# Residual, second layer norm and transpose/split hand-off at the head of the expert phase, regrouped into whole-stage loops

A Trainium2 kernel in raw Bass, reviewed for correctness before it was run.

## The reference

~~~python
import numpy as np
import jax
import jax.numpy as jnp
def _softmax(x, axis=-1):
    return jax.nn.softmax(x, axis=axis)
def _gelu(x):
    return jax.nn.gelu(x, approximate=True)
def _silu(x):
    return jax.nn.silu(x)
def _sigmoid(x):
    return jax.nn.sigmoid(x)
def _layernorm(x, axis=-1, eps=1e-05):
    m = jnp.mean(x, axis=axis, keepdims=True)
    v = jnp.var(x, axis=axis, keepdims=True)
    return (x - m) / jnp.sqrt(v + eps)
def _scatter_add(tgt, idx, src, axis=0):
    return tgt.at[idx].add(src)
def _segment_sum(src, seg, n):
    return jax.ops.segment_sum(src, seg, n)
kernel_name = 'mk_gnn_ffn_d1_gnn_r32_f297f7'
def setup_inputs(seed: int=0):
    np.random.seed(seed)
    _w = jnp.asarray
    def _rec_inputs():
        import jax
        import jax.numpy as jnp
        _gk = jax.random.key(seed)
        x = -8.776e-05 + 1 * jax.random.normal(jax.random.fold_in(_gk, 1), (625, 256), jnp.float32)
        src = jax.random.randint(jax.random.fold_in(_gk, 2), (20000,), 0, 625, jnp.int32)
        dst = jnp.minimum((625 * jax.random.uniform(jax.random.fold_in(_gk, 3), (20000,)) ** 2.0).astype(jnp.int32), 19999)
        _o = jnp.argsort(dst, stable=True)
        src = src[_o]
        dst = dst[_o]
        edge_attr_256 = 2.93046e-05 + 1.00006 * jax.random.normal(jax.random.fold_in(_gk, 11), (20000, 256), jnp.float32)
        return (x, src, dst, edge_attr_256)
    x, src, dst, edge_attr_256 = _rec_inputs()
    def _L0_gnn_setup():
        import jax, jax.numpy as jnp
        import numpy as np
        N = 625
        E = 10000
        F = 256
        EPS = 1e-05
        def _bn(h, gamma, beta):
            mu = h.mean(axis=0)
            var = h.var(axis=0)
            return (h - mu) * jax.lax.rsqrt(var + EPS) * gamma + beta
        key = jax.random.key(seed)
        ks = jax.random.split(key, 8)
        s = 0.02
        inp = {'x': jax.random.normal(ks[0], (N, F), jnp.float32), 'edge_index': jax.random.randint(ks[1], (2, E), 0, N), 'edge_attr': jax.random.normal(ks[2], (E, F), jnp.float32), 'W1f': jax.random.normal(ks[3], (3 * F, F), jnp.float32) * s, 'b1f': jnp.zeros((F,), jnp.float32), 'W2f': jax.random.normal(ks[4], (F, F), jnp.float32) * s, 'b2f': jnp.zeros((F,), jnp.float32), 'W1m': jax.random.normal(ks[5], (3 * F, F), jnp.float32) * s, 'b1m': jnp.zeros((F,), jnp.float32), 'W2m': jax.random.normal(ks[6], (F, F), jnp.float32) * s, 'b2m': jnp.zeros((F,), jnp.float32), 'g_int': jnp.ones((F,), jnp.float32), 'beta_int': jnp.zeros((F,), jnp.float32), 'g_bn': jnp.ones((F,), jnp.float32), 'beta_bn': jnp.zeros((F,), jnp.float32)}
        return inp
    _L0_gnn_all = _L0_gnn_setup()
    _L0_gnn_in = {k: v for k, v in _L0_gnn_all.items() if k in ('W1f', 'b1f', 'W2f', 'b2f', 'W1m', 'b1m', 'W2m', 'b2m', 'g_int', 'beta_int', 'g_bn', 'beta_bn')}
    del _L0_gnn_all
    def _L0_ffn_setup():
        import jax, jax.numpy as jnp
        import numpy as np
        D_MODEL = 256
        EXPERT_DIM = 512
        NUM_EXPERTS = 8
        TOP_K = 2
        SEQ_LEN = 64
        BATCH = 2
        key = jax.random.key(seed)
        ks = jax.random.split(key, 8)
        s = 0.02
        x = jax.random.normal(ks[0], (SEQ_LEN, BATCH, D_MODEL), dtype=jnp.float32)
        Wg = jax.random.normal(ks[1], (D_MODEL, NUM_EXPERTS), dtype=jnp.float32) * s
        bg = jax.random.normal(ks[2], (NUM_EXPERTS,), dtype=jnp.float32) * s
        bias = jnp.zeros((NUM_EXPERTS,), dtype=jnp.float32)
        W1 = jax.random.normal(ks[3], (NUM_EXPERTS, D_MODEL, EXPERT_DIM), dtype=jnp.float32) * s
        b1 = jax.random.normal(ks[4], (NUM_EXPERTS, EXPERT_DIM), dtype=jnp.float32) * s
        W2 = jax.random.normal(ks[5], (NUM_EXPERTS, EXPERT_DIM, D_MODEL), dtype=jnp.float32) * s
        b2 = jax.random.normal(ks[6], (NUM_EXPERTS, D_MODEL), dtype=jnp.float32) * s
        return {'x': x, 'Wg': Wg, 'bg': bg, 'bias': bias, 'W1': W1, 'b1': b1, 'W2': W2, 'b2': b2}
    _L0_ffn_all = _L0_ffn_setup()
    _L0_ffn_in = {k: v for k, v in _L0_ffn_all.items() if k in ('Wg', 'bg', 'bias', 'W1', 'b1', 'W2', 'b2')}
    del _L0_ffn_all
    return {'x': x, 'src': src, 'dst': dst, 'edge_attr_256': edge_attr_256, 'L0_gnn_W1f': _L0_gnn_in['W1f'], 'L0_gnn_b1f': _L0_gnn_in['b1f'], 'L0_gnn_W2f': _L0_gnn_in['W2f'], 'L0_gnn_b2f': _L0_gnn_in['b2f'], 'L0_gnn_W1m': _L0_gnn_in['W1m'], 'L0_gnn_b1m': _L0_gnn_in['b1m'], 'L0_gnn_W2m': _L0_gnn_in['W2m'], 'L0_gnn_b2m': _L0_gnn_in['b2m'], 'L0_gnn_g_int': _L0_gnn_in['g_int'], 'L0_gnn_beta_int': _L0_gnn_in['beta_int'], 'L0_gnn_g_bn': _L0_gnn_in['g_bn'], 'L0_gnn_beta_bn': _L0_gnn_in['beta_bn'], 'L0_ffn_Wg': _L0_ffn_in['Wg'], 'L0_ffn_bg': _L0_ffn_in['bg'], 'L0_ffn_bias': _L0_ffn_in['bias'], 'L0_ffn_W1': _L0_ffn_in['W1'], 'L0_ffn_b1': _L0_ffn_in['b1'], 'L0_ffn_W2': _L0_ffn_in['W2'], 'L0_ffn_b2': _L0_ffn_in['b2']}
def reference(x, src, dst, edge_attr_256, L0_gnn_W1f, L0_gnn_b1f, L0_gnn_W2f, L0_gnn_b2f, L0_gnn_W1m, L0_gnn_b1m, L0_gnn_W2m, L0_gnn_b2m, L0_gnn_g_int, L0_gnn_beta_int, L0_gnn_g_bn, L0_gnn_beta_bn, L0_ffn_Wg, L0_ffn_bg, L0_ffn_bias, L0_ffn_W1, L0_ffn_b1, L0_ffn_W2, L0_ffn_b2):
    import jax
    import jax.numpy as jnp
    def _L0_gnn_ref(x, edge_index, edge_attr, W1f, b1f, W2f, b2f, W1m, b1m, W2m, b2m, g_int, beta_int, g_bn, beta_bn):
        import jax, jax.numpy as jnp
        import numpy as np
        N = 625
        E = 10000
        F = 256
        EPS = 1e-05
        def _bn(h, gamma, beta):
            mu = h.mean(axis=0)
            var = h.var(axis=0)
            return (h - mu) * jax.lax.rsqrt(var + EPS) * gamma + beta
        src = edge_index[0]
        dst = edge_index[1]
        h = jnp.concatenate([x[dst], x[src], edge_attr], axis=1)
        gate = jax.nn.sigmoid(_bn(jax.nn.silu(h @ W1f + b1f) @ W2f + b2f, g_int, beta_int))
        msg = gate * (jax.nn.silu(h @ W1m + b1m) @ W2m + b2m)
        agg = jax.ops.segment_sum(msg, dst, num_segments=N)
        return jax.nn.relu(x + _bn(agg, g_bn, beta_bn))
    def _L0_ffn_ref(x, Wg, bg, bias, W1, b1, W2, b2):
        import jax, jax.numpy as jnp
        import numpy as np
        D_MODEL = 256
        EXPERT_DIM = 512
        NUM_EXPERTS = 8
        TOP_K = 2
        SEQ_LEN = 64
        BATCH = 2
        x_flat = x.reshape(-1, D_MODEL)
        gate_logits = x_flat @ Wg + bg + bias
        topk_vals, topk_idx = jax.lax.top_k(gate_logits, TOP_K)
        topk_w = jax.nn.softmax(topk_vals, axis=-1)
        combine = (jax.nn.one_hot(topk_idx, NUM_EXPERTS, dtype=x.dtype) * topk_w[..., None]).sum(axis=1)
        h = jax.nn.relu(jnp.einsum('td,edh->teh', x_flat, W1) + b1)
        y = jnp.einsum('teh,ehd->ted', h, W2) + b2
        out = jnp.einsum('ted,te->td', y, combine)
        return out.reshape(x.shape)
    edge_index = jnp.stack([src, dst])
    x = x + _L0_gnn_ref(_layernorm(x, axis=-1), edge_index, edge_attr_256, L0_gnn_W1f, L0_gnn_b1f, L0_gnn_W2f, L0_gnn_b2f, L0_gnn_W1m, L0_gnn_b1m, L0_gnn_W2m, L0_gnn_b2m, L0_gnn_g_int, L0_gnn_beta_int, L0_gnn_g_bn, L0_gnn_beta_bn)
    x = x + _L0_ffn_ref(_layernorm(x, axis=-1)[None], L0_ffn_Wg, L0_ffn_bg, L0_ffn_bias, L0_ffn_W1, L0_ffn_b1, L0_ffn_W2, L0_ffn_b2)[0]
    return x
_drawn_inputs = setup_inputs
def setup_inputs(seed=0):
    import zlib
    import numpy as np
    out = dict(_drawn_inputs(seed))
    spreads = {'L0_gnn_b1f': (0.0, 0.8),
     'L0_gnn_b2f': (0.0, 2.0),
     'L0_gnn_b1m': (0.0, 0.1),
     'L0_gnn_b2m': (0.0, 0.1),
     'L0_gnn_g_int': (1.0, 0.6),
     'L0_gnn_beta_int': (0.0, 0.8),
     'L0_gnn_g_bn': (1.0, 0.2),
     'L0_gnn_beta_bn': (0.0, 0.1),
     'L0_ffn_bias': (0.0, 0.288)}
    factors = {'L0_ffn_bg': 6.391, 'L0_ffn_b1': 23.648, 'L0_ffn_b2': 6.786}
    for name, (base, spread) in spreads.items():
        noise = np.random.default_rng([zlib.crc32(name.encode()), seed]).standard_normal(out[name].shape)
        drawn = base * np.exp(spread * noise) if base else spread * noise
        out[name] = jnp.asarray(drawn.astype(out[name].dtype))
    for name, factor in factors.items():
        out[name] = (out[name] * factor).astype(out[name].dtype)
    return out
~~~

## The kernel before

This version passed the check below.

Parts that the change does not touch are left out, as marked.

~~~python
from contextlib import ExitStack
import concourse.bass as bass
from concourse import mybir
F32 = mybir.dt.float32
F32R = mybir.dt.float32r
I32 = mybir.dt.int32
ALU = mybir.AluOpType
ACT = mybir.ActivationFunctionType
AX_X = mybir.AxisListType.X
P = 128
def gnn_moe(nc, x, src, dst, edge_attr, W1f, b1f, W2f, b2f, W1m, b1m, W2m, b2m,
            g_int, beta_int, g_bn, beta_bn, Wg, bg, bias, W1, b1, W2, b2, out):
    N, F = x.shape
    E = edge_attr.shape[0]
    NE, _, H = W1.shape
    TP = 125
    TP16 = TP // 16 * 16
    NT = N // TP
    T = 4
    G = T * TP
    NG = E // G
    NQUAD = NG // 4
    KF = F // P
    KH = H // P
    F2 = 2 * F
    C = F2 // P
    EPS = 1e-5
    assert N == NT * TP and E == NG * G and NG % 4 == 0 and F == KF * P and F2 <= 512
    NPAD = N + N % 2
    HALF = [(0, 314), (314, NPAD)]
    PASSES = ((0, 0), (0, 1), (1, 0))
    table_dst = nc.dram_tensor("table_dst", (N, F2), F32, kind="Internal").ap()
    table_src = nc.dram_tensor("table_src", (N, F2), F32, kind="Internal").ap()
    z_gate = nc.dram_tensor("z_gate", (NG, P, KF, G), F32, kind="Internal").ap()
    h_val = nc.dram_tensor("h_val", (NG, P, KF, G), F32, kind="Internal").ap()
# ... lines 36 to 45 left out
    with whole:
        def sb(stack, name, shape, dt=F32, side="left"):
            return stack.enter_context(nc.sbuf_tensor(name, shape, dt, side=side))
        def ps(stack, name, shape, dt=F32):
            return stack.enter_context(nc.psum_tensor(name, shape, dt))
        def sems(stack, *names):
            return [stack.enter_context(nc.semaphore(n)) for n in names]
# ... lines 53 to 102 left out
        with ExitStack() as s:
# ... lines 104 to 117 left out
            with nc.Block(no_gpsimd_drain=True) as block:
                @block.sync
                def _(sp):
                    sp.dma_start(x_sb[:], x_v).then_inc(x_in, 16)
                    for b, w in enumerate((W1f, W1m)):
                        sp.dma_start(w1ab[:, :, :, b * F:(b + 1) * F], w[0:2 * F, :].rearrange(
# ... lines 124 to 147 left out
                def _(pool):
# ... lines 149 to 151 left out
                    nc.gpsimd.affine_select(out=ident[:], in_=ident[:], compare_op=ALU.not_equal, fill=1.0,
                                            base=0, pattern=[[-1, P]], channel_multiplier=1).then_inc(ident_ok, 1)
                    for b in range(2):
                        pool.wait_ge(idx_in[b], 32)
                        gather_dst(pool, b)
                @block.vector
                def _(dve):
                    dve.wait_ge(x_in, 16)
                    for t in range(NT):
                        nc.vector.bn_stats(ln_stats[:, t, :], x_sb[:, t, :]).then_inc(dve_done, 1)
                    for t in range(NT):
                        dve.wait_ge(dve_done, t + 1)
                        nc.vector.bn_aggr(ln_mv[:, t, :], ln_stats[:, t, :]).then_inc(dve_done, 1)
                    dve.wait_ge(dve_done, 2 * NT)
                    nc.vector.tensor_scalar(ln_std[:], ln_mv[:, :, 1], EPS, None, ALU.add).then_inc(dve_done, 1)
                    dve.wait_ge(std_ok, 1)
                    nc.vector.reciprocal(ln_std[:], ln_std[:]).then_inc(dve_done, 1)
                    dve.wait_ge(dve_done, 2 * NT + 2)
                    for t in range(NT):
                        nc.vector.tensor_scalar(xln[:, t, :], x_sb[:, t, :], ln_mv[:, t, 0:1], ln_std[:, t:t + 1],
                                                ALU.subtract, ALU.mult).then_inc(xln_ok, 1)
                    def weights_lo(a):
                        dve.wait_ge(wab_hi, a + 1)
                        nc.vector.tensor_tensor(w1ab_hl[1][:, a], w1ab[:, a], w1ab_hl[0][:, a],
                                                ALU.subtract).then_inc(wab_lo, 1)
                    weights_lo(0)
                    for t in range(NT):
                        dve.wait_ge(xT_hi, t + 1)
                        nc.vector.tensor_tensor(xT_hl[1][:, :, t * TP:(t + 1) * TP], p_xT[t % 4],
                                                xT_hl[0][:, :, t * TP:(t + 1) * TP], ALU.subtract).then_inc(xT_lo, 1)
                    weights_lo(1)
                    dve.wait_ge(b_in, 32)
# ... lines 184 to 186 left out
                    dve.wait_ge(w1_split, 1)
                    nc.vector.tensor_tensor(w1_hl[1][:], w1raw[:], w1_hl[0][:], ALU.subtract).then_inc(w1_split, 1)
                    dve.wait_ge(w2_split, 1)
                    nc.vector.tensor_tensor(w2g_hl[1][:], w2raw[:, 0:KF], w2g_hl[0][:],
                                            ALU.subtract).then_inc(w2_split, 1)
                    nc.vector.tensor_tensor(w2v_hl[1][:], w2raw[:, KF:C], w2v_hl[0][:],
                                            ALU.subtract).then_inc(w2_split, 1)
                @block.scalar
                def _(act):
                    act.wait_ge(dve_done, 2 * NT + 1)
                    nc.scalar.activation(ln_std[:], ln_std[:], ACT.Sqrt).then_inc(std_ok, 1)
                    act.wait_ge(w_in, 32)
                    nc.scalar.copy(w1ab_hl[0][:, 0], w1ab[:, 0]).then_inc(wab_hi, 1)
                    for t in range(NT):
                        act.wait_ge(xT_psum, t + 1)
                        nc.scalar.copy(xT_hl[0][:, :, t * TP:(t + 1) * TP], p_xT[t % 4]).then_inc(xT_hi, 1)
                    nc.scalar.copy(w1ab_hl[0][:, 1], w1ab[:, 1]).then_inc(wab_hi, 1)
                    act.wait_ge(w_in2, 64)
                    nc.scalar.copy(w1_hl[0][:], w1raw[:]).then_inc(w1_split, 1)
                    nc.scalar.copy(w2g_hl[0][:], w2raw[:, 0:KF])
                    nc.scalar.copy(w2v_hl[0][:], w2raw[:, KF:C]).then_inc(w2_split, 1)
                    act.wait_ge(ident_ok, 1)
                    nc.scalar.activation(warm[:], warm[:], ACT.Silu)
                    for t in range(NT):
                        act.wait_ge(row_psum, NT + t + 1)
                        nc.scalar.copy(rows[1][:, t, :], p_row[(NT + t) % 4]).then_inc(src_ok, 1)
                @block.tensor
                def _(pe):
# ... lines 215 to 252 left out
        def hidden_hi(act, i, b):
            act.wait_ge(hv_in[b], 16 * i + 16)
            nc.scalar.copy(hvT_hl[b % 2][0][:], hv[b][:]).then_inc(hv_hi, 1)
        def split_hidden(pool, g, b):
            pool.wait_ge(hv_hi, g + 1)
            nc.gpsimd.tensor_tensor(hvT_hl[b % 2][1][:], hv[b][:], hvT_hl[b % 2][0][:],
                                    ALU.subtract).then_inc(hv_lo, 1)
        def groups(eng, step):
            for b in range(4):
# ... lines 262 to 267 left out
        with ExitStack() as s:
# ... lines 269 to 283 left out
            with nc.Block(no_gpsimd_drain=True) as block:
# ... lines 285 to 339 left out
                def _(act):
                    def ea_hi(g):
                        for k in range(KF):
                            act.wait_ge(eaT_psum, KF * g + k + 1)
                            nc.scalar.copy(eaT_hl[0][:, k, :], p_eaT[k][:, 0:G]).then_inc(eaT_hi, 1)
                    def copy_gates(g, first=False):
                        for j in range(KF):
                            act.wait_ge(zg_psum, KF * g + j + 1)
                            if not first:
                                act.wait_ge(zg_stored, 16 * g)
                                act.wait_ge(zg_stats, KF * g)
                            nc.scalar.copy(zg_st[:, j, :], p_z[j][:, 0:G]).then_inc(zg_copied, 1)
                    def step(i, b, first=False, last=False):
                        g = 4 * i + b
# ... lines 354 to 377 left out
                def _(dve):
                    def ea_lo(g):
                        for k in range(KF):
                            dve.wait_ge(eaT_hi, KF * g + k + 1)
                            nc.vector.tensor_tensor(eaT_hl[1][:, k, :], p_eaT[k][:, 0:G], eaT_hl[0][:, k, :],
                                                    ALU.subtract).then_inc(eaT_lo, 1)
                    def gate_statistics(g):
                        for j in range(KF):
# ... lines 386 to 395 left out
                    def step(i, b, first=False, last=False):
# ... lines 397 to 406 left out
                        for k in range(KF):
                            dve.wait_ge(silu_ok, KF * g + k + 1)
                            nc.vector.tensor_tensor(h_hl[b % 2][1][:, k, :], h_full[k][:], h_hl[b % 2][0][:, k, :],
                                                    ALU.subtract).then_inc(h_lo_ok, 1)
                        if first and b == 0:
                            dve.wait_ge(dst_in, 16)
# ... lines 413 to 415 left out
                        if first and b == 3:
                            dve.wait_ge(counted, 2 * NT + 3)
                            nc.vector.tensor_tensor(active_col[:], count[:, 0:NT], count[:, 1:NT + 1],
                                                    ALU.subtract).then_inc(active_ok, 1)
                    ea_lo(0)
                    groups(dve, step)
# ... lines 422 to 495 left out
        with ExitStack() as s:
# ... lines 497 to 511 left out
            with nc.Block(no_gpsimd_drain=True) as block:
# ... lines 513 to 526 left out
                def _(pool):
                    nc.gpsimd.iota(node_id[:], pattern=[[1, N]], base=0, channel_multiplier=0,
                                   allow_small_or_imprecise_dtypes=True).then_inc(ids_ok, 1)
                    def step(i, b, first=False, last=False):
                        if not (last and b >= 2):
                            split_hidden(pool, 4 * i + b + 2, (b + 2) % 4)
                        if last and b >= 2:
                            e = b - 2
                            pool.wait_ge(w1e_hi, e + 1)
                            nc.gpsimd.tensor_tensor(w1e[e][1][:], raw1[e][:], w1e[e][0][:],
                                                    ALU.subtract).then_inc(w1e_lo, 1)
                            pool.wait_ge(w2e_hi, e + 1)
                            nc.gpsimd.tensor_tensor(w2e[e][1][:], raw2[e][:], w2e[e][0][:],
                                                    ALU.subtract).then_inc(w2e_lo, 1)
                    groups(pool, step)
                @block.scalar
                def _(act):
# ... lines 544 to 549 left out
                    def step(i, b, first=False, last=False):
# ... lines 551 to 554 left out
                        for j in range(KF):
                            act.wait_ge(msg_psum, KF * g + j + 1)
                            nc.scalar.copy(msg[:, 0, :, j * P:(j + 1) * P], p_msg[j][0:TP]).then_inc(msg_hi, 1)
                        if not (last and b == 3):
                            sigmoid(i + (b == 3), (b + 1) % 4)
                        if last:
                            act.wait_ge(raw_in[b // 2], 32)
                            if b % 2 == 0:
                                nc.scalar.copy(w1e[b // 2][0][:], raw1[b // 2][:]).then_inc(w1e_hi, 1)
                            else:
                                nc.scalar.copy(w2e[b // 2][0][:], raw2[b // 2][:]).then_inc(w2e_hi, 1)
                    act.wait_ge(chain, 2)
                    nc.scalar.activation(tmp[:, 0, :], tmp[:, 0, :], ACT.Sqrt).then_inc(std2_ok, 1)
                    act.wait_ge(bn_ok, 1)
                    sigmoid(0, 0)
                    groups(act, step)
                    act.wait_ge(summed, 1)
                    nc.scalar.copy(agg[:, 0:2, :], p_agg[0][:]).then_inc(agg_ok, 1)
                @block.vector
                def _(dve):
# ... lines 575 to 577 left out
                    dve.wait_ge(chain, 1)
                    nc.vector.tensor_scalar(tmp[:, 0, :], mv[:, :, 1], EPS, None, ALU.add).then_inc(chain, 1)
                    nc.vector.memset(zeros[:], 0.0).then_inc(zero_ok, 1)
                    dve.wait_ge(zero_ok, 1)
                    nc.vector.tensor_copy(zeros_r[:], zeros[:]).then_inc(zero_ok, 1)
                    dve.wait_ge(std2_ok, 1)
                    nc.vector.reciprocal(tmp[:, 1, :], tmp[:, 0, :]).then_inc(chain, 1)
                    dve.wait_ge(chain, 3)
                    nc.vector.tensor_tensor(tmp[:, 1, :], tmp[:, 1, :], vecs[:, 0, :], ALU.mult).then_inc(chain, 1)
                    nc.vector.tensor_tensor(tmp[:, 2, :], mv[:, :, 0], vecs[:, 2, :], ALU.add).then_inc(chain, 1)
                    dve.wait_ge(chain, 5)
                    nc.vector.tensor_tensor(tmp[:, 2, :], vecs[:, 2, :], tmp[:, 2, :],
                                            ALU.subtract).then_inc(chain, 1)
                    dve.wait_ge(chain, 6)
                    nc.vector.tensor_tensor(tmp[:, 3, :], tmp[:, 2, :], tmp[:, 1, :], ALU.mult).then_inc(chain, 1)
                    dve.wait_ge(chain, 7)
                    nc.vector.tensor_tensor(tmp[:, 3, :], tmp[:, 3, :], vecs[:, 1, :], ALU.add).then_inc(bn_ok, 1)
                    flags = [dve.alloc_register(f"dve_active{n}") for n in range(NT)]
                    def message(j, g, b):
                        dve.wait_ge(v_psum, KF * g + j + 1)
                        dve.wait_ge(gate_ok, KF * g + j + 1)
                        nc.vector.scalar_tensor_tensor(out=msgT[:, j, :], in0=p_v[j][:, 0:G],
                                                       scalar=vecs[:, 3, j:j + 1], in1=gate[b][:, j, :],
                                                       op0=ALU.add, op1=ALU.mult).then_inc(msgT_ok, 1)
                    def one_hot(g, par):
                        for n in range(NT):
# ... lines 604 to 610 left out
                    def step(i, b, first=False, last=False):
                        g = 4 * i + b
                        for j in range(KF):
                            dve.wait_ge(msg_hi, KF * g + j + 1)
                            nc.vector.tensor_tensor(msg[:, 1, :, j * P:(j + 1) * P], p_msg[j][0:TP],
                                                    msg[:, 0, :, j * P:(j + 1) * P],
                                                    ALU.subtract).then_inc(msg_lo, 1)
                        if not (last and b == 3):
                            dve.load(flags, active[:, bass.ds((g + 1) * NT, NT)])
# ... lines 620 to 633 left out
                def _(pe):
# ... lines 635 to 645 left out
                    def step(i, b, first=False, last=False):
                        g = 4 * i + b
                        pe.load(flags, active[:, bass.ds(g * NT, NT)])
                        for j in range(KF):
                            pe.wait_ge(msgT_ok, KF * g + j + 1)
                            for t in range(T):
                                done = nc.tensor.transpose(p_msg[j][0:TP, t, :], msgT[:, j, t * TP:(t + 1) * TP],
                                                           ident[:])
                            done.then_inc(msg_psum, 1)
                        if not (last and b == 3):
                            second_layer(g + 1, (b + 1) % 2)
# ... lines 657 to 674 left out
        with ExitStack() as s:
            NH = 2 * KH
            ND = 3
# ... lines 678 to 684 left out
            gate_b = sb(s, "gate_b", [TP, 2, NE])
            dev = sb(s, "dev", [TP, NT, F])
            sq = sb(s, "sq", [TP, NT, F])
            rs = sb(s, "rs", [TP, F])
            wg_sb = sb(s, "wg_sb", [P, KF, NE])
            b1_sb = sb(s, "b1_sb", [NE * KH, P])
            b2_sb = sb(s, "b2_sb", [NE, F])
            expert_id = sb(s, "expert_id", [TP, NT, NE])
            rt = sb(s, "rt", [TP, 5, NT, NE])
            rs1 = sb(s, "rs1", [TP, 8, NT])
            wT = sb(s, "wT", [NE, NT, TP])
            b1e = [sb(s, f"b1e{b}", [P, KH]) for b in range(2)]
            hid = [sb(s, f"hid{b}", [P, 314]) for b in range(4)]
            hT_hl = [[sb(s, f"hT{b}_{n}", [P, KH, NPAD], F32R) for n in ("hi", "lo")] for b in range(2)]
            p_h = [ps(s, f"p_h{b}", [P, 512]) for b in range(4)]
            p_y01 = [ps(s, f"p_y{b}", [P, 512]) for b in range(2)]
            p_y = [bank[0:TP, 0:F] for bank in p_y01]
            p_a = ps(s, "p_a", [P, 512])
            p_b = ps(s, "p_b", [P, 512])
            p_sum, p_var = p_h[0][0:TP, 0:F], p_h[1][0:TP, 0:F]
            p_xnT = [bank[:, 0:KF * TP].rearrange("p (k n) -> p k n", k=KF)
                     for bank in (p_h[2], p_h[3], p_y01[0], p_y01[1], p_b)]
            b2_bank = (p_a, p_b, p_h[0])
            p_log = p_b[0:TP, 0:NT * NE].rearrange("p (t e) -> p t e", t=NT)
            (n_in, ids2_ok, ones_ok, chain2, pre_add, dev_ok, sum_psum, sq_ok, var_psum, std3_ok, std4_ok,
             x1_ok, xn_ok, xnT_psum, xnT_hi, xnT_lo, log_psum, log_ok, exp_ok, weight_ok, wT_psum, wT_ok,
             b1_psum, b1T_ok, b2_psum, b2_ok, pad_ok, h_psum, hid_ok, h_split, y_psum, y_added, out_in,
             bias_ok, xnT_ok, rs_ok, norm_ok, stats_ok, aggr_ok, ln_var_ok, rstd_ok) = sems(
                s, "n_in", "ids2_ok", "ones_ok", "chain2", "pre_add", "dev_ok", "sum_psum", "sq_ok", "var_psum",
                "std3_ok", "std4_ok", "x1_ok", "xn_ok", "xnT_psum", "xnT_hi_s", "xnT_lo_s", "log_psum",
                "log_ok", "exp_ok", "weight_ok", "wT_psum", "wT_ok", "b1_psum", "b1T_ok", "b2_psum",
                "b2_ok", "pad_ok", "h_psum", "hid_ok", "h_split", "y_psum", "y_added", "out_in", "bias_ok",
                "xnT_ok", "rs_ok", "norm_ok", "stats_ok", "aggr_ok", "ln_var_ok", "rstd_ok")
            logit, pick1, pick2, pen, rest = (rt[:, n] for n in range(5))
            top1, top2, diff, expd, id1, id2, w1st, w2nd = (rs1[:, n, :] for n in range(8))
            def over_experts(v):
                return v.rearrange("p (t a) -> p t a", a=1).broadcast_to((TP, NT, NE))
            def over_nodes(v):
                return v.rearrange("p (a e) -> p a e", a=1).broadcast_to((TP, NT, NE))
            with nc.Block(no_gpsimd_drain=True) as block:
                @block.sync
                def _(sp):
                    for n, v in enumerate((g_bn, beta_bn)):
                        sp.dma_start(bn_rows[:, n, :], spread(v, F)).then_inc(n_in, 16)
                    for n, v in enumerate((bg, bias)):
                        sp.dma_start(gate_b[:, n, :], spread(v, NE)).then_inc(n_in, 16)
                    sp.dma_start(wg_sb[:], Wg.rearrange("(k p) e -> p k e", p=P)).then_inc(n_in, 16)
                    sp.dma_start(b1_sb[:], b1.rearrange("e (m p) -> (e m) p", p=P)).then_inc(n_in, 16)
                    sp.dma_start(b2_sb[:], b2).then_inc(n_in, 16)
                    with sp.Fori(1, NE // 2) as i:
                        for b in range(2):
                            e = 2 * i + b
                            sp.wait_ge(w1e_lo, e - 1)
                            sp.dma_start(raw1[b][:], W1[e].rearrange("(k p) n -> p k n", p=P)).then_inc(
                                raw_in[b], 16)
                            sp.wait_ge(w2e_lo, e - 1)
                            sp.dma_start(raw2[b][:], W2[e].rearrange("(k p) n -> p k n", p=P)).then_inc(
                                raw_in[b], 16)
                    for t in range(NT):
                        sp.wait_ge(y_added, NT * NE - NT + t + 1)
# ... lines 745 to 747 left out
                def _(pool):
                    pool.wait_ge(n_in, 16 * 7)
                    for t in range(NT):
                        nc.gpsimd.tensor_tensor(xln[:, t, :], xln[:, t, :], bn_rows[:, 1, :],
                                                ALU.add).then_inc(pre_add, 1)
                    nc.gpsimd.iota(expert_id[:], pattern=[[0, NT], [1, NE]], base=0, channel_multiplier=0,
                                   allow_small_or_imprecise_dtypes=True).then_inc(ids2_ok, 1)
                    pool.wait_ge(dev_ok, NT)
                    pool.wait_ge(sq_ok, NT)
                    pool.wait_ge(pre_add, NT)
                    pool.wait_ge(rs_ok, 1)
                    for t in range(ND, NT):
                        nc.gpsimd.tensor_tensor(dev[:, t, :], dev[:, t, :], rs[:], ALU.mult).then_inc(norm_ok, 1)
                    for t in range(ND, NT):
                        pool.wait_ge(norm_ok, t - ND + 1)
                        nc.gpsimd.tensor_tensor(dev[:, t, :], dev[:, t, :], xln[:, t, :], ALU.add).then_inc(norm_ok, 1)
                    for t in range(NT):
                        cols = slice(t * TP, (t + 1) * TP)
                        pool.wait_ge(xnT_lo, t + 1)
                        nc.gpsimd.tensor_tensor(xnT[:, :, cols], xnT_hl[0][:, :, cols], xnT_hl[1][:, :, cols],
                                                ALU.add).then_inc(xnT_ok, 1)
                @block.scalar
                def _(act):
                    nc.scalar.activation(warm[:], warm[:], ACT.Sqrt)
                    for t in range(NT):
                        act.wait_ge(dev_ok, t + 1)
                        nc.scalar.activation(sq[:, t, :], dev[:, t, :], ACT.Square).then_inc(sq_ok, 1)
                    act.wait_ge(chain2, 1)
                    nc.scalar.activation(rs[:], rs[:], ACT.Sqrt).then_inc(std3_ok, 1)
                    act.wait_ge(pad_ok, 2)
                    nc.scalar.copy(xnT_hl[0][:, :, N:NPAD], xnT[:, :, N:NPAD]).then_inc(pad_ok, 1)
                    for n in range(NT + 2):
                        if n < NT:
                            act.wait_ge(ln_var_ok, n + 1)
                            nc.scalar.activation(ln_std[:, n:n + 1], ln_std[:, n:n + 1], ACT.Sqrt).then_inc(std4_ok, 1)
                        if n >= 2:
                            t = n - 2
                            act.wait_ge(xnT_psum, t + 1)
                            nc.scalar.copy(xnT_hl[0][:, :, t * TP:(t + 1) * TP], p_xnT[t]).then_inc(xnT_hi, 1)
                    act.wait_ge(b1T_ok, 1)
                    for b in range(2):
                        nc.scalar.copy(b1e[b][:], b1T[:, b * KH:(b + 1) * KH]).then_inc(bias_ok, 1)
                    def hidden(i, b, pieces=range(KH), first=False, start=False):
                        e = 2 * i + b
                        act.wait_ge(bias_ok, e + 1)
                        for m in pieces:
                            for q, (lo, up) in enumerate(HALF):
                                n = 2 * m + q
                                act.wait_ge(h_psum, NH * e + n + 1)
                                if not (start and n < 4):
                                    act.wait_ge(h_split, NH * e + n - 3)
                                if not first:
                                    act.wait_ge(y_psum, NT * (e - 1))
                                nc.scalar.activation(hT_hl[b][0][:, m, lo:up], p_h[n % 4][:, 0:up - lo], ACT.Relu,
                                                     bias=b1e[b][:, m:m + 1])
                                nc.scalar.activation(hid[n % 4][:, 0:up - lo], p_h[n % 4][:, 0:up - lo], ACT.Relu,
                                                     bias=b1e[b][:, m:m + 1]).then_inc(hid_ok, 1)
                    def split1(i, b):
                        e = 2 * i + b
                        act.wait_ge(raw_in[b], 32 * i + 32)
                        act.wait_ge(h_psum, NH * (e - 1))
                        nc.scalar.copy(w1e[b][0][:], raw1[b][:]).then_inc(w1e_hi, 1)
                        nc.scalar.copy(b1e[b][:], b1T[:, bass.ds(e * KH, KH)]).then_inc(bias_ok, 1)
                    def split2(i, b):
                        act.wait_ge(y_psum, NT * (2 * i + b - 1))
                        nc.scalar.copy(w2e[b][0][:], raw2[b][:]).then_inc(w2e_hi, 1)
                    hidden(0, 0, first=True, start=True)
                    nc.scalar.activation(warm[:], warm[:], ACT.Exp)
# ... lines 816 to 833 left out
                def _(dve):
                    done = [0]
                    def then(ins):
                        done[0] += 1
                        ins.then_inc(chain2, 1)
                        dve.wait_ge(chain2, done[0])
                    nc.vector.memset(ones[:], 1.0).then_inc(ones_ok, 1)
                    nc.vector.memset(xnT[:, :, N:NPAD], 0.0).then_inc(pad_ok, 1)
                    dve.wait_ge(pad_ok, 1)
                    nc.vector.tensor_copy(xnT_hl[1][:, :, N:NPAD], xnT[:, :, N:NPAD]).then_inc(pad_ok, 1)
                    dve.wait_ge(sum_psum, 1)
                    for t in range(NT):
                        nc.vector.scalar_tensor_tensor(out=dev[:, t, :], in0=p_sum, scalar=-1.0 / N,
                                                       in1=agg[:, t, :], op0=ALU.mult, op1=ALU.add).then_inc(dev_ok, 1)
                    dve.wait_ge(var_psum, 1)
                    then(nc.vector.tensor_scalar(rs[:], p_var, 1.0 / N, EPS, ALU.mult, ALU.add))
                    dve.wait_ge(std3_ok, 1)
                    then(nc.vector.reciprocal(rs[:], rs[:]))
                    dve.wait_ge(n_in, 16 * 7)
                    then(nc.vector.tensor_tensor(rs[:], rs[:], bn_rows[:, 0, :], ALU.mult))
                    dve.sem_inc(rs_ok, 1)
                    base = done[0]
                    dve.wait_ge(dev_ok, NT)
                    dve.wait_ge(sq_ok, NT)
                    for t in range(ND):
                        nc.vector.tensor_tensor(dev[:, t, :], dev[:, t, :], rs[:], ALU.mult).then_inc(chain2, 1)
                    for t in range(ND):
                        dve.wait_ge(chain2, base + t + 1)
                        dve.wait_ge(pre_add, t + 1)
                        nc.vector.tensor_tensor(dev[:, t, :], dev[:, t, :], xln[:, t, :], ALU.add).then_inc(chain2, 1)
                    for n in range(NT + 4):
                        if n < NT:
                            if n < ND:
                                dve.wait_ge(chain2, base + ND + n + 1)
                            else:
                                dve.wait_ge(norm_ok, 2 * (NT - ND) - NT + n + 1)
                            nc.vector.scalar_tensor_tensor(out=x_sb[:, n, :], in0=dev[:, n, :], scalar=0.0,
                                                           in1=x_sb[:, n, :], op0=ALU.max,
                                                           op1=ALU.add).then_inc(x1_ok, 1)
                        if 0 <= n - 1 < NT:
                            dve.wait_ge(stats_ok, n)
                            nc.vector.bn_aggr(ln_mv[:, n - 1, :], ln_stats[:, n - 1, :]).then_inc(aggr_ok, 1)
                        if n < NT:
                            dve.wait_ge(x1_ok, n + 1)
                            nc.vector.bn_stats(ln_stats[:, n, :], x_sb[:, n, :]).then_inc(stats_ok, 1)
                        if 0 <= n - 1 < NT:
                            dve.wait_ge(aggr_ok, n)
                            nc.vector.tensor_scalar(ln_std[:, n - 1:n], ln_mv[:, n - 1, 1:2], EPS, None,
                                                    ALU.add).then_inc(ln_var_ok, 1)
                        if 0 <= n - 2 < NT:
                            t = n - 2
                            dve.wait_ge(std4_ok, t + 1)
                            nc.vector.reciprocal(ln_std[:, t:t + 1], ln_std[:, t:t + 1]).then_inc(rstd_ok, 1)
                            dve.wait_ge(rstd_ok, t + 1)
                            nc.vector.tensor_scalar(xln[:, t, :], x_sb[:, t, :], ln_mv[:, t, 0:1],
                                                    ln_std[:, t:t + 1], ALU.subtract, ALU.mult).then_inc(xn_ok, 1)
                        if n == NT + 1:
                            dve.wait_ge(b1_psum, 1)
                            nc.vector.tensor_copy(b1T[:], p_a[:, 0:NE * KH]).then_inc(b1T_ok, 1)
                        if 0 <= n - 4 < NT:
                            t = n - 4
                            dve.wait_ge(xnT_hi, t + 1)
                            nc.vector.tensor_tensor(xnT_hl[1][:, :, t * TP:(t + 1) * TP], p_xnT[t],
                                                    xnT_hl[0][:, :, t * TP:(t + 1) * TP],
                                                    ALU.subtract).then_inc(xnT_lo, 1)
                    done[0] = base + 2 * ND
                    def hidden_lo(i, b, pieces=range(KH)):
                        for m in pieces:
                            for q, (lo, up) in enumerate(HALF):
                                n = 2 * m + q
                                dve.wait_ge(hid_ok, NH * (2 * i + b) + n + 1)
                                nc.vector.tensor_tensor(hT_hl[b][1][:, m, lo:up], hid[n % 4][:, 0:up - lo],
                                                        hT_hl[b][0][:, m, lo:up], ALU.subtract).then_inc(h_split, 1)
                    def split1(i, b):
                        dve.wait_ge(w1e_hi, 2 * i + b + 1)
                        nc.vector.tensor_tensor(w1e[b][1][:], raw1[b][:], w1e[b][0][:],
                                                ALU.subtract).then_inc(w1e_lo, 1)
                    def split2(i, b):
                        dve.wait_ge(w2e_hi, 2 * i + b + 1)
                        nc.vector.tensor_tensor(w2e[b][1][:], raw2[b][:], w2e[b][0][:],
                                                ALU.subtract).then_inc(w2e_lo, 1)
                    def add(i, b, tiles=range(NT), first=False):
                        e = 2 * i + b
                        for t in tiles:
                            dve.wait_ge(y_psum, NT * e + t + 1)
                            if not first:
                                dve.wait_ge(y_added, NT * e - NT + t + 1)
                            nc.vector.scalar_tensor_tensor(out=acc[:, t, :], in0=p_y[(b + t) % 2],
                                                           scalar=weight[:, t, bass.ds(e, 1)],
                                                           in1=x_sb[:, t, :] if first else acc[:, t, :],
                                                           op0=ALU.mult, op1=ALU.add).then_inc(y_added, 1)
                    def pick(table, top, number, chosen):
                        then(nc.vector.tensor_reduce(top, table, AX_X, ALU.max))
                        then(nc.vector.tensor_tensor(pen, table, over_experts(top), ALU.is_lt))
                        then(nc.vector.scalar_tensor_tensor(out=pen, in0=pen, scalar=float(NE), in1=expert_id[:],
# ... lines 929 to 940 left out
                    pick(rest, top2, id2, pick2)
                    nc.vector.tensor_tensor(diff, top2, top1, ALU.subtract).then_inc(log_ok, 1)
                    hidden_lo(0, 1, range(KH - 1))
                    dve.wait_ge(exp_ok, 1)
# ... lines 945 to 988 left out
                def _(pe):
# ... lines 990 to 993 left out
                    pe.wait_ge(n_in, 16 * 7)
                    nc.tensor.transpose(p_a[:, 0:NE * KH], b1_sb[:], ident[0:NE * KH, 0:NE * KH]).then_inc(
                        b1_psum, 1)
                    for t in range(NT):
# ... lines 998 to 1000 left out
                    for t in range(NT):
                        pe.wait_ge(xn_ok, t + 1)
                        for k in range(KF):
                            last = nc.tensor.transpose(p_xnT[t][:, k, :], xln[:, t, k * P:(k + 1) * P],
                                                       ident[0:TP, 0:TP])
                        last.then_inc(xnT_psum, 1)
                    def first_product(i, b, first=False):
                        e = 2 * i + b
# ... lines 1009 to 1022 left out
                    def second_product(i, b, first=False):
# ... lines 1024 to 1026 left out
                        for t in range(NT):
# ... lines 1028 to 1037 left out
                            last.then_inc(y_psum, 1)
                    pe.wait_ge(xnT_lo, NT)
                    pe.wait_ge(pad_ok, 3)
                    first_product(0, 0, first=True)
                    pe.wait_ge(xnT_ok, NT)
                    for t in range(NT):
                        for k in range(KF):
# ... lines 1045 to 1049 left out
                    pe.wait_ge(weight_ok, 1)
                    pe.wait_ge(b1T_ok, 1)
                    for t in range(NT):
                        to = p_a[0:NE, t * TP:(t + 1) * TP] if t < 4 else p_b[0:NE, 0:TP]
# ... lines 1054 to 1069 left out
_INS = ["x", "src", "dst", "edge_attr_256", "L0_gnn_W1f", "L0_gnn_b1f", "L0_gnn_W2f", "L0_gnn_b2f", "L0_gnn_W1m",
# ... lines 1071 to 1073 left out
def kernel(**inputs):
# ... lines 1075 to 1080 left out
    for name in _INS:
        a = _np.ascontiguousarray(inputs[name])
        arrays[f"in_{name}_dram"] = a
        args.append(nc.dram_tensor(f"in_{name}_dram", a.shape, _mybir.dt.from_np(a.dtype), kind="ExternalInput").ap())
    out = nc.dram_tensor("out_0_dram", inputs["x"].shape, _mybir.dt.float32, kind="ExternalOutput").ap()
# ... lines 1086 to 1089 left out
~~~

## The change

The second layer norm of the last phase is written stage by stage instead of as a software pipeline over node tiles. The Vector engine finishes the residual for all five tiles, then all the statistics, then one add of epsilon. One Scalar square root and one reciprocal then cover the whole `ln_std` tile. The normalised tiles follow in one run, and after them the `b1T` copy and the high/low split of the transposed activations. Four semaphores that only served the pipeline are dropped, with `chain2` and `std4_ok` ordering the new stages.

~~~diff
--- before.py
+++ after.py
@@ -708,14 +708,14 @@
             p_log = p_b[0:TP, 0:NT * NE].rearrange("p (t e) -> p t e", t=NT)
             (n_in, ids2_ok, ones_ok, chain2, pre_add, dev_ok, sum_psum, sq_ok, var_psum, std3_ok, std4_ok,
              x1_ok, xn_ok, xnT_psum, xnT_hi, xnT_lo, log_psum, log_ok, exp_ok, weight_ok, wT_psum, wT_ok,
              b1_psum, b1T_ok, b2_psum, b2_ok, pad_ok, h_psum, hid_ok, h_split, y_psum, y_added, out_in,
-             bias_ok, xnT_ok, rs_ok, norm_ok, stats_ok, aggr_ok, ln_var_ok, rstd_ok) = sems(
+             bias_ok, xnT_ok, rs_ok, norm_ok) = sems(
                 s, "n_in", "ids2_ok", "ones_ok", "chain2", "pre_add", "dev_ok", "sum_psum", "sq_ok", "var_psum",
                 "std3_ok", "std4_ok", "x1_ok", "xn_ok", "xnT_psum", "xnT_hi_s", "xnT_lo_s", "log_psum",
                 "log_ok", "exp_ok", "weight_ok", "wT_psum", "wT_ok", "b1_psum", "b1T_ok", "b2_psum",
                 "b2_ok", "pad_ok", "h_psum", "hid_ok", "h_split", "y_psum", "y_added", "out_in", "bias_ok",
-                "xnT_ok", "rs_ok", "norm_ok", "stats_ok", "aggr_ok", "ln_var_ok", "rstd_ok")
+                "xnT_ok", "rs_ok", "norm_ok")
             logit, pick1, pick2, pen, rest = (rt[:, n] for n in range(5))
             top1, top2, diff, expd, id1, id2, w1st, w2nd = (rs1[:, n, :] for n in range(8))
             def over_experts(v):
                 return v.rearrange("p (t a) -> p t a", a=1).broadcast_to((TP, NT, NE))
@@ -773,19 +773,16 @@
                         act.wait_ge(dev_ok, t + 1)
                         nc.scalar.activation(sq[:, t, :], dev[:, t, :], ACT.Square).then_inc(sq_ok, 1)
                     act.wait_ge(chain2, 1)
                     nc.scalar.activation(rs[:], rs[:], ACT.Sqrt).then_inc(std3_ok, 1)
+                    act.wait_ge(std4_ok, 1)
+                    nc.scalar.activation(ln_std[:], ln_std[:], ACT.Sqrt).then_inc(std4_ok, 1)
                     act.wait_ge(pad_ok, 2)
                     nc.scalar.copy(xnT_hl[0][:, :, N:NPAD], xnT[:, :, N:NPAD]).then_inc(pad_ok, 1)
-                    for n in range(NT + 2):
-                        if n < NT:
-                            act.wait_ge(ln_var_ok, n + 1)
-                            nc.scalar.activation(ln_std[:, n:n + 1], ln_std[:, n:n + 1], ACT.Sqrt).then_inc(std4_ok, 1)
-                        if n >= 2:
-                            t = n - 2
-                            act.wait_ge(xnT_psum, t + 1)
-                            nc.scalar.copy(xnT_hl[0][:, :, t * TP:(t + 1) * TP], p_xnT[t]).then_inc(xnT_hi, 1)
                     act.wait_ge(b1T_ok, 1)
+                    for t in range(NT):
+                        act.wait_ge(xnT_psum, t + 1)
+                        nc.scalar.copy(xnT_hl[0][:, :, t * TP:(t + 1) * TP], p_xnT[t]).then_inc(xnT_hi, 1)
                     for b in range(2):
                         nc.scalar.copy(b1e[b][:], b1T[:, b * KH:(b + 1) * KH]).then_inc(bias_ok, 1)
                     def hidden(i, b, pieces=range(KH), first=False, start=False):
                         e = 2 * i + b
@@ -860,44 +857,35 @@
                     for t in range(ND):
                         dve.wait_ge(chain2, base + t + 1)
                         dve.wait_ge(pre_add, t + 1)
                         nc.vector.tensor_tensor(dev[:, t, :], dev[:, t, :], xln[:, t, :], ALU.add).then_inc(chain2, 1)
-                    for n in range(NT + 4):
-                        if n < NT:
-                            if n < ND:
-                                dve.wait_ge(chain2, base + ND + n + 1)
-                            else:
-                                dve.wait_ge(norm_ok, 2 * (NT - ND) - NT + n + 1)
-                            nc.vector.scalar_tensor_tensor(out=x_sb[:, n, :], in0=dev[:, n, :], scalar=0.0,
-                                                           in1=x_sb[:, n, :], op0=ALU.max,
-                                                           op1=ALU.add).then_inc(x1_ok, 1)
-                        if 0 <= n - 1 < NT:
-                            dve.wait_ge(stats_ok, n)
-                            nc.vector.bn_aggr(ln_mv[:, n - 1, :], ln_stats[:, n - 1, :]).then_inc(aggr_ok, 1)
-                        if n < NT:
-                            dve.wait_ge(x1_ok, n + 1)
-                            nc.vector.bn_stats(ln_stats[:, n, :], x_sb[:, n, :]).then_inc(stats_ok, 1)
-                        if 0 <= n - 1 < NT:
-                            dve.wait_ge(aggr_ok, n)
-                            nc.vector.tensor_scalar(ln_std[:, n - 1:n], ln_mv[:, n - 1, 1:2], EPS, None,
-                                                    ALU.add).then_inc(ln_var_ok, 1)
-                        if 0 <= n - 2 < NT:
-                            t = n - 2
-                            dve.wait_ge(std4_ok, t + 1)
-                            nc.vector.reciprocal(ln_std[:, t:t + 1], ln_std[:, t:t + 1]).then_inc(rstd_ok, 1)
-                            dve.wait_ge(rstd_ok, t + 1)
-                            nc.vector.tensor_scalar(xln[:, t, :], x_sb[:, t, :], ln_mv[:, t, 0:1],
-                                                    ln_std[:, t:t + 1], ALU.subtract, ALU.mult).then_inc(xn_ok, 1)
-                        if n == NT + 1:
-                            dve.wait_ge(b1_psum, 1)
-                            nc.vector.tensor_copy(b1T[:], p_a[:, 0:NE * KH]).then_inc(b1T_ok, 1)
-                        if 0 <= n - 4 < NT:
-                            t = n - 4
-                            dve.wait_ge(xnT_hi, t + 1)
-                            nc.vector.tensor_tensor(xnT_hl[1][:, :, t * TP:(t + 1) * TP], p_xnT[t],
-                                                    xnT_hl[0][:, :, t * TP:(t + 1) * TP],
-                                                    ALU.subtract).then_inc(xnT_lo, 1)
-                    done[0] = base + 2 * ND
+                    for t in range(NT):
+                        if t < ND:
+                            dve.wait_ge(chain2, base + ND + t + 1)
+                        else:
+                            dve.wait_ge(norm_ok, 2 * (NT - ND) - NT + t + 1)
+                        nc.vector.scalar_tensor_tensor(out=x_sb[:, t, :], in0=dev[:, t, :], scalar=0.0,
+                                                       in1=x_sb[:, t, :], op0=ALU.max, op1=ALU.add).then_inc(x1_ok, 1)
+                    for t in range(NT):
+                        dve.wait_ge(x1_ok, t + 1)
+                        nc.vector.bn_stats(ln_stats[:, t, :], x_sb[:, t, :]).then_inc(chain2, 1)
+                    for t in range(NT):
+                        dve.wait_ge(chain2, base + 2 * ND + t + 1)
+                        nc.vector.bn_aggr(ln_mv[:, t, :], ln_stats[:, t, :]).then_inc(chain2, 1)
+                    dve.wait_ge(chain2, base + 2 * ND + 2 * NT)
+                    done[0] = base + 2 * ND + 2 * NT
+                    nc.vector.tensor_scalar(ln_std[:], ln_mv[:, :, 1], EPS, None, ALU.add).then_inc(std4_ok, 1)
+                    dve.wait_ge(std4_ok, 2)
+                    then(nc.vector.reciprocal(ln_std[:], ln_std[:]))
+                    for t in range(NT):
+                        nc.vector.tensor_scalar(xln[:, t, :], x_sb[:, t, :], ln_mv[:, t, 0:1], ln_std[:, t:t + 1],
+                                                ALU.subtract, ALU.mult).then_inc(xn_ok, 1)
+                    dve.wait_ge(b1_psum, 1)
+                    nc.vector.tensor_copy(b1T[:], p_a[:, 0:NE * KH]).then_inc(b1T_ok, 1)
+                    for t in range(NT):
+                        dve.wait_ge(xnT_hi, t + 1)
+                        nc.vector.tensor_tensor(xnT_hl[1][:, :, t * TP:(t + 1) * TP], p_xnT[t],
+                                                xnT_hl[0][:, :, t * TP:(t + 1) * TP], ALU.subtract).then_inc(xnT_lo, 1)
                     def hidden_lo(i, b, pieces=range(KH)):
                         for m in pieces:
                             for q, (lo, up) in enumerate(HALF):
                                 n = 2 * m + q
~~~

## The check

The check is the build for the chip, then a run in the instruction-level simulator with its race detector on. The run must end, and the outputs must be finite and agree with the reference within bounds. The ways it can end:

A. it passes
B. a data race: two accesses to the same memory (SBUF, PSUM or DRAM) that nothing orders, a PSUM bank conflict among them
C. a semaphore race: a wait that different increments can meet, or an increment or clear that is not ordered with a wait and can change what the wait sees
D. deadlock or hang: instructions wait on each other for ever, whether the build finds the cycle, the simulator stops, or the run times out
E. NaN or inf turns up in an output or on the way
F. wrong values: finite, but they differ from the reference by more than the check allows
G. a read of memory that was never written or still holds another tile's data, or an access out of bounds
H. the build refuses the kernel: no space, an operand or instruction that the hardware rules do not allow, or a check of the builder such as low-precision accumulation
I. the chip stops the program with an error

## The review, before the run

Sizes used below: NT = 5, ND = 3, TP = 125, KF = 2.

**`chain2` counts.** This deserves the least trust, because one counter now covers more work and later code relies on `done[0]`.
- Three `then` calls (variance, reciprocal, gamma) give `base` = 3.
- The three products raise it to 6 and the three sums to 9. The residual loop waits `base + ND + t + 1`, which is 7, 8, 9.
- The five `bn_stats` take it to 14. Each `bn_aggr` waits `base + 2 * ND + t + 1`, which is 10 to 14.
- The five `bn_aggr` take it to 19, and `dve.wait_ge(chain2, base + 2 * ND + 2 * NT)` waits for 19.
- `done[0]` is set to 19 before `then(nc.vector.reciprocal(...))`, which raises it to 20 and waits for 20.
- Nothing from there to `hidden_lo` adds to `chain2`, so later `then` calls start from the right value.
- All its increments come from the Vector engine in program order. The phase-1 norm uses the same form with `dve_done`.
- The only outside wait shown is `act.wait_ge(chain2, 1)`, whose meaning is unchanged.

**`std4_ok` and `ln_std`.** The Vector add gives 1. The Scalar engine waits for 1, takes the root in place and gives 2. The Vector engine waits for 2 before the reciprocal. The Scalar increment cannot come before its own wait, so neither wait can be met by the wrong increment. `then` orders the reciprocal before `ln_std[:, t:t + 1]` is read as a scalar.

**`x_sb`, `ln_stats`, `ln_mv`.** Each `bn_stats` waits `x1_ok` at t + 1. Each `bn_aggr` waits for its own statistics. The whole-tile read `ln_mv[:, :, 1]` comes after 19. The normalising reads follow that wait on the same engine.

**`xln` written again.** Its old contents are read by Vector for tiles 0 to 2 and by GpSimd for tiles 3 and 4. The Vector sums are covered by `chain2` ≥ 9. The GpSimd sums raise `norm_ok` to 3 and 4, and `2 * (NT - ND) - NT + t + 1` evaluates to exactly 3 and 4 there. Every old read is finished before the first overwrite. PE transposes wait `xn_ok` at t + 1.

**PSUM banks.** `p_xnT` uses five different banks: `p_h[2]`, `p_h[3]`, both `p_y01` banks and `p_b`.
- PE writes a later tile's bank while Scalar and Vector read earlier ones.
- For one tile, Scalar reads after `xnT_psum` and Vector reads after `xnT_hi`, so the two reads are ordered.
- The `b1T` copy reads `p_a`, which holds no `p_xnT` tile. It is ordered after its transpose by `b1_psum`, and PE's later reuse waits `b1T_ok`.
- `first_product` overwrites `p_h` only after `xnT_lo` reaches NT, which implies all Scalar reads through `xnT_hi`.
- `p_sum` and `p_var` were consumed before any `xn_ok`.

**Deadlock.** Scalar now waits `b1T_ok` before its first `xnT_hi` copy. Vector issues the `b1T` copy before its first wait on `xnT_hi`, and that copy needs only `b1_psum`. PE transposes `b1_sb` before it needs `xn_ok`. Scalar's earlier wait on `std4_ok` depends on Vector and GpSimd work, which needs from Scalar only `sq_ok` and `std3_ok`, both already issued. The pad copy now comes after that root, but only PE's wait `pad_ok` ≥ 3 before `first_product` needs it. No cycle is found.

**Bias path.** `b1e` copies come after `b1T_ok` on Scalar, and `bias_ok` keeps its two initial increments.

**Removed semaphores.** `stats_ok`, `aggr_ok`, `ln_var_ok` and `rstd_ok` leave both the tuple and the name list at the same tail positions. No use remains in the code shown.

**Shapes and numerics.** The whole-tile `tensor_scalar`, root and reciprocal match the phase-1 forms, which already build. Each element goes through the same operations, so values and top-2 choices should not move.

**Residual doubt.** Code left out could hold a fixed `chain2` value or another use of `std4_ok`. The visible code goes through `then` and gives no sign of either.

Chances: A 93%, B 2%, C 1.5%, D 1.5%, E 0.3%, F 0.7%, G 0.3%, H 0.5%, I 0.2%.

Forecast: A

## The result

The version passed the check.

## Which parts matter

Each of these was run through the same check:

- the change without its part at lines 712 to 712 (from `bias_ok, xnT_ok, rs_ok, norm_ok, stats_ok, aggr_ok, ln_var_ok, rstd_ok`) of the kernel before: was refused by the build ("ValueError: not enough values to unpack (expected 41, got 37) /   line 1074, in kernel: gnn_moe(nc, *args, out) /   line 709, in gnn_moe: (n_in, ids2_ok, ones_ok, chain2, pre_add, dev_ok, sum_psum, sq_ok, var_psum, std3_ok, std4_ok,")

## Why

The change replaces a pipeline over tiles by whole stages. It holds because each stage counts onto semaphores whose values come out exactly, and because two reordered waits still meet in the right order. NT is 5 and ND is 3.

**The `chain2` count.** Three `then` calls give `base` = 3, three products give 6 and three sums give 9. The five `bn_stats` make 10 to 14, which are the values `dve.wait_ge(chain2, base + 2 * ND + t + 1)` asks for before each `bn_aggr`. The five `bn_aggr` make 15 to 19, and `dve.wait_ge(chain2, base + 2 * ND + 2 * NT)` asks for 19 before `ln_mv[:, :, 1]` is read across all tiles. The line `done[0] = base + 2 * ND + 2 * NT` then brings the Python count level, so the reciprocal's `then` waits for 20. Without that line, `done[0]` would still be 3. The wait would ask for 4, pass at once, and leave the normalising `tensor_scalar` unordered after the reciprocal it reads from (not run).

**The `std4_ok` handshake.** Two engines raise one semaphore. The Vector add makes it 1. `act.wait_ge(std4_ok, 1)` holds back the root that makes it 2, and `dve.wait_ge(std4_ok, 2)` holds back the reciprocal. The root cannot raise it before the add has, so no wait can be met by the wrong increment. A Vector wait for 1 would have let the reciprocal run over `ln_std` while the root was working on it (not run).

**`b1T_ok` against `xnT_hi`.** On the Scalar engine `act.wait_ge(b1T_ok, 1)` now stands before the loop of `xnT_hi` copies. On the Vector engine the `b1T` copy stands before the loop that waits `xnT_hi`. That copy's own wait is on `b1_psum`, whose transpose PE issues before its `xn_ok` loop. What the Vector steps before it need from Scalar in this block (`sq_ok`, `std3_ok`, the second `std4_ok`) is raised before Scalar's `b1T_ok` wait. Had the `b1T` copy been placed after the `xnT_lo` loop, Vector would have waited for `xnT_hi` while Scalar waited for `b1T_ok`, and neither could go on (not run).

**`xln` overwritten.** The old `xln` tiles 0 to 2 are read by Vector sums, covered by `chain2` at 7 to 9. Tiles 3 and 4 are read by GpSimd sums, which raise `norm_ok` to 3 and 4. The wait `2 * (NT - ND) - NT + t + 1` equals 3 and 4 for those tiles. All five residual waits now come before the first new `xln` write.

**PSUM.** The five `p_xnT` views lie in five banks, and `b1T` is read from `p_a`, a sixth. Within one bank PE is followed by Scalar through `xnT_psum`, and Scalar by Vector through `xnT_hi`. `pe.wait_ge(xnT_lo, NT)` precedes `first_product`.

**What the runs show.** The whole change passed. Keeping the old tuple tail at line 712 while the name list was shortened stopped the build with "not enough values to unpack (expected 41, got 37)". This shows that the two lists must shrink together. It says nothing about the ordering.

The evidence does not settle which of the waits above are needed, since none was removed in a run. It gives no timing either.

## On a chip

The Trainium skill, "VectorE: DVE Perf Modes", says that back-to-back Vector instructions do not make a read after a write safe without a semaphore; the visible code waits at each such step, but only the simulator has run it. The skill's "ScalarE: Activation LUTs" reports measured square-root errors of up to 58 ULP for inputs in [1, 2). Whether a near tie in the top-2 choice of experts falls the same way on a chip is open; that root was in the earlier version too.

## The review in hindsight

The forecast of A was right. Two steps decided it. The first carried `chain2` from `base` = 3 through 9, 14 and 19 and checked that `done[0]` was set to 19 before the next `then`. The second placed the `b1T` copy on the Vector engine before its first `xnT_hi` wait, which closed one new chance of a deadlock.

The check that the four semaphore names left "both the tuple and the name list at the same tail positions" is the only point that a run with a part left out tested: the build refused the mismatched lists.

The residual doubt about left-out lines was fair, and the pass shows that nothing there conflicts under the simulator. No real flaw stands out.

## What to carry to other kernels

When a per-tile pipeline is regrouped into whole stages that share a counting semaphore, recount every increment with numbers and check that any Python-side running total is set level before the next helper uses it. When a wait moves earlier on one engine, find the instruction that meets it on the other engine and check that it comes before any wait that depends, directly or through a third engine, on the first engine's later work. When semaphores are dropped, shorten the unpacking tuple and the list of names together, since the build refuses a mismatch in length.
